# A change to a kernel

A Trainium2 kernel in raw Bass. Each change is traced through the code before it is run; then its result is given, and at the end why.

## The inputs

From the reference program:

~~~python
kernel_name = 'mk_prb_d1_jaxref_r8_53a8ca'
_drawn_inputs = setup_inputs
def setup_inputs(seed: int=0):
    np.random.seed(seed)
    _w = jnp.asarray
    def _L0_attn_setup():
        import math
        import jax, jax.numpy as jnp
        import numpy as np
        B, T, C, H = (1, 512, 128, 16)
        HD = C // H
        def get_slopes(n):
            def pow2(n):
                start = 2 ** (-2 ** (-(math.log2(n) - 3)))
                return [start * start ** i for i in range(n)]
            if math.log2(n).is_integer():
                return pow2(n)
            cp2 = 2 ** math.floor(math.log2(n))
            return pow2(cp2) + get_slopes(2 * cp2)[0::2][:n - cp2]
        key = jax.random.key(seed)
        ks = jax.random.split(key, 5)
        x = jax.random.normal(ks[0], (B, T, C), dtype=jnp.float32)
        mk = lambda k: 0.02 * jax.random.normal(k, (C, C), dtype=jnp.float32)
        return {'x': x, 'Wq': mk(ks[1]), 'bq': jnp.zeros((C,), jnp.float32), 'Wk': mk(ks[2]), 'bk': jnp.zeros((C,), jnp.float32), 'Wv': mk(ks[3]), 'bv': jnp.zeros((C,), jnp.float32), 'Wo': 0.02 / math.sqrt(24) * jax.random.normal(ks[4], (C, C), dtype=jnp.float32), 'bo': jnp.zeros((C,), jnp.float32)}
    _L0_attn_in = _L0_attn_setup()
    def _L0_ffn_setup():
        import jax, jax.numpy as jnp
        import numpy as np
        D_MODEL = 128
        HIDDEN = 512
        NUM_EXPERTS = 8
        TOP_K = 2
        DEPTH = 12
        DEPTH_SCALE = 1.0 / np.sqrt(DEPTH)
        key = jax.random.key(seed)
        k_x, k_r, k_g, k_u, k_d = jax.random.split(key, 5)
        s_in = 1.0 / np.sqrt(D_MODEL)
        s_hid = 1.0 / np.sqrt(HIDDEN)
        return {'x': jax.random.normal(k_x, (2, 256, D_MODEL), dtype=jnp.float32), 'Wr': jax.random.normal(k_r, (D_MODEL, NUM_EXPERTS), dtype=jnp.float32) * s_in, 'Wg': jax.random.normal(k_g, (NUM_EXPERTS, D_MODEL, HIDDEN), dtype=jnp.float32) * s_in, 'Wu': jax.random.normal(k_u, (NUM_EXPERTS, D_MODEL, HIDDEN), dtype=jnp.float32) * s_in, 'Wd': jax.random.normal(k_d, (NUM_EXPERTS, HIDDEN, D_MODEL), dtype=jnp.float32) * s_hid}
    _L0_ffn_in = _L0_ffn_setup()
    _d = {'L0_attn_x': _L0_attn_in['x'], 'L0_attn_Wq': _L0_attn_in['Wq'], 'L0_attn_bq': _L0_attn_in['bq'], 'L0_attn_Wk': _L0_attn_in['Wk'], 'L0_attn_bk': _L0_attn_in['bk'], 'L0_attn_Wv': _L0_attn_in['Wv'], 'L0_attn_bv': _L0_attn_in['bv'], 'L0_attn_Wo': _L0_attn_in['Wo'], 'L0_attn_bo': _L0_attn_in['bo'], 'L0_ffn_Wr': _L0_ffn_in['Wr'], 'L0_ffn_Wg': _L0_ffn_in['Wg'], 'L0_ffn_Wu': _L0_ffn_in['Wu'], 'L0_ffn_Wd': _L0_ffn_in['Wd']}
    _x0 = _d['L0_attn_x']
    _d['L0_attn_x'] = jax.random.normal(jax.random.fold_in(jax.random.key(seed), 1), (4, 1024, 128), dtype=_x0.dtype)
    del _x0
    return _d
def setup_inputs(seed=0):
    import zlib
    import numpy as np
    out = dict(_drawn_inputs(seed))
    spreads = {'L0_attn_bq': (0.0, 0.8),
     'L0_attn_bk': (0.0, 0.8),
     'L0_attn_bv': (0.0, 0.8),
     'L0_attn_bo': (0.0, 0.1)}
    factors = {'L0_attn_Wq': 8.0, 'L0_attn_Wk': 8.0, 'L0_attn_Wv': 8.0, 'L0_attn_Wo': 8.0}
    for name, (base, spread) in spreads.items():
        noise = np.random.default_rng([zlib.crc32(name.encode()), seed]).standard_normal(out[name].shape)
        drawn = base * np.exp(spread * noise) if base else spread * noise
        out[name] = jnp.asarray(drawn.astype(out[name].dtype))
    for name, factor in factors.items():
        out[name] = (out[name] * factor).astype(out[name].dtype)
    return out
~~~

## The kernel

This version passes the check below. Parts that the changes do not touch are left out, as marked.

~~~python
import numpy as np
import concourse.bass as bass
from concourse import mybir
from contextlib import ExitStack
fp32 = mybir.dt.float32
bf16 = mybir.dt.bfloat16
i32 = mybir.dt.int32
u32 = mybir.dt.uint32
u16 = mybir.dt.uint16
ALU = mybir.AluOpType
ACT = mybir.ActivationFunctionType
AX = mybir.AxisListType
P = 128
B, T, C = 4, 1024, 128
H, HD = 16, 8
N = B * T
NT = N // P
BT = T // P
HG = 4
NHG = H // HG
G = B * NHG
HALF = T // 2
QT = HALF // P
PARTS = 3
SPLIT = PARTS * PARTS * HD
ROW_ONE = SPLIT
ROW_ZERO = ROW_ONE + PARTS
ROW_MAX = 99
ROWS = ROW_MAX + PARTS
STEP = 5
STEPS = (P - 1) // STEP
ROWS_DIAG = ROWS + STEPS
E, TOPK, HID = 8, 2, 512
HC = HID // P
SLOT_TILES = N * TOPK // P + E
ROW = C + 2
PAD = 8
NEG = -3.0e38
EPS = 1e-5
DEPTH_SCALE = 1.0 / np.sqrt(12)
UNITS = 12
SEQ0 = UNITS * HG + 1
SEQ = UNITS * HG + 2
class Count:
    def __init__(self, c, i=None, a=0):
        self.c, self.i, self.a = c, i, a
    def __add__(self, k):
        return Count(self.c + k, self.i, self.a)
    def __mul__(self, k):
        return Count(self.c * k, self.i, self.a * k)
    def __floordiv__(self, k):
        assert self.a % k == 0
        return Count(self.c // k, self.i, self.a // k)
    def __mod__(self, k):
        assert self.a % k == 0
        return self.c % k
    def v(self):
        return self.c if self.i is None else self.i * self.a + self.c
def max_unit(u):
    if u < 4:
        return u, 0, P * (u + 1), True
    if u < 8:
        return u, 0, HALF, False
    return u - 4, 1, P * (u - 7), True
def prob_unit(u):
    if u < 4:
        return 0, u, P * u, True
    if u < 8:
        return 1, u - 4, 0, False
    return 1, u - 4, P * (u - 8), True
def truncated_parts(a):
    parts, rest = [], a.astype(np.float32)
    for _ in range(PARTS):
        bits = rest.view(np.uint32) & np.uint32(0xFFFF0000)
        parts.append((bits >> 16).astype(np.uint16))
        rest = rest - bits.view(np.float32)
    return parts
def constants(nc):
# ... lines 79 to 83 left out
    alibi = np.tile(parts, (B, 1, 1, 1))
# ... lines 85 to 94 left out
    before = np.where(i[:, None] < i[None, :], 0x3F80, 0).astype(np.uint16)
# ... lines 96 to 100 left out
def build(nc, x, Wq, bq, Wk, bk, Wv, bv, Wo, bo, Wr, Wg, Wu, Wd, out):
    alibi, eye, causal, before, fixed_q, fixed_k = [t.ap() for t in constants(nc)]
    q_split = nc.dram_tensor("q_split", [G, HG, (2 * PARTS - 1) * HD, T], bf16).ap()
    k_split = nc.dram_tensor("k_split", [G, HG, PARTS * HD, T], bf16).ap()
    slots = nc.dram_tensor("slots", [SLOT_TILES * P, ROW], fp32).ap()
    routed = nc.dram_tensor("routed", [N * TOPK + PAD * P, C], fp32).ap()
    ctx = ExitStack()
    with ctx:
        def sb(name, shape, dt=fp32):
            return ctx.enter_context(nc.sbuf_tensor(name, shape, dt))
        def sem(name):
            return ctx.enter_context(nc.semaphore(name))
        def sems(name, n=2):
            return [sem(f"{name}{i}") for i in range(n)]
        ps = ctx.enter_context(nc.psum_tensor("ps", [P, 8, HALF], fp32))
# ... lines 116 to 118 left out
        weights = sb("weights", [P, E * 3 * HID])
        wg_sb = weights[:, 0:E * HID]
        wu_sb = weights[:, E * HID:2 * E * HID]
        wd_sb = weights[:, 2 * E * HID:3 * E * HID]
# ... lines 123 to 137 left out
        ident = sb("ident", [P, P])
# ... lines 139 to 157 left out
        ex = sb("ex", [P, 6, E])
        exi = sb("exi", [P, 2, E], i32)
        eidx = sb("eidx", [P, NT * E])
        meta = sb("meta", [P, NT, TOPK, 3])
        tile_no = sb("tile_no", [1, SLOT_TILES])
        owner = sb("owner", [1, SLOT_TILES * E])
        owner_f = sb("owner_f", [1, SLOT_TILES])
        owner_i = sb("owner_i", [1, SLOT_TILES], i32)
        stage = [sb(f"stage{i}", [P, ROW]) for i in range(2)]
        stage_idx = [sb(f"stage_idx{i}", [P, 1], u32) for i in range(2)]
        padrow = sb("padrow", [P, PAD, ROW])
        row_in = [sb(f"row_in{i}", [P, ROW]) for i in range(4)]
        row_t = [sb(f"row_t{i}", [P, P]) for i in range(2)]
        gate = [sb(f"gate{i}", [P, HID]) for i in range(2)]
        hid = [sb(f"hid{i}", [P, HID]) for i in range(2)]
        hid_t = [sb(f"hid_t{i}", [P, HID]) for i in range(2)]
        y_out = [sb(f"y_out{i}", [P, C]) for i in range(2)]
        y_idx = [sb(f"y_idx{i}", [P, 1], u32) for i in range(4)]
        heads = ot
        at_sb = hid
        xres = gate
        xbo = hid_t
        yres = [prob_sb[:, i * 2 * HALF:(i + 1) * 2 * HALF] for i in range(2)]
        fin = [prob_sb[:, (4 + i) * HALF:(5 + i) * HALF] for i in range(2)]
        s_const, s_bias, s_fixed, s_ones, s_pad, s_padded, s_iota = [sem("s_" + n) for n in (
            "const", "bias", "fixed", "ones", "pad", "padded", "iota")]
        s_x, s_rest, s_part2, s_part3, s_split = [sems("s_" + n) for n in ("x", "rest", "part2", "part3", "split")]
        s_xc, s_sq, s_var, s_std, s_ln, s_xn, s_xt_ps, s_xt, s_qk_ps, s_qk, s_v_ps, s_v, s_lg_ps, s_lg = [
            sem("s_" + n) for n in ("xc", "sq", "var", "std", "ln", "xn", "xt_ps", "xt", "qk_ps", "qk", "v_ps", "v",
                                    "lg_ps", "lg")]
        s_rt, s_gap, s_gap_exp, s_mask, s_count, s_meta, s_owner, s_weights = [sem("s_" + n) for n in (
            "rt", "gap", "gap_exp", "mask", "count", "meta", "owner", "weights")]
        s_load = [sems(f"s_load{i}_") for i in range(2)]
        s_chunk = sem("s_chunk")
        s_read = sem("s_read")
        s_mx = sem("s_mx")
        s_mpart = sem("s_mpart")
        s_mt = sem("s_mt")
        s_mrow = sems("s_mrow")
        s_score = sem("s_score")
        s_exp = sem("s_exp")
        s_causal = sem("s_causal")
        s_vcopy = sem("s_vcopy")
        s_pv = sem("s_pv")
        s_ocopy = sem("s_ocopy")
        s_ot = sem("s_ot")
        s_rden = sem("s_rden")
        s_norm = sem("s_norm")
        s_staged = sem("s_staged")
        s_scatter = sems("s_scatter")
        s_heads, s_at_ps, s_at, s_wo, s_xbo, s_res = [sem("s_" + n) for n in ("heads", "at_ps", "at", "wo", "xbo", "res")]
        s_xres = sems("s_xres")
        s_row = sems("s_row", 4)
        s_row_ps, s_row_t, s_gate_ps, s_up_ps, s_gate, s_hid, s_hid_ps, s_hid_t, s_y_ps, s_y, s_yidx = [
            sem("s_" + n) for n in ("row_ps", "row_t", "gate_ps", "up_ps", "gate", "hid", "hid_ps", "hid_t", "y_ps",
                                    "y", "yidx")]
        s_routed = sems("s_routed")
        s_yres = sems("s_yres")
        s_acc, s_fin = sem("s_acc"), sem("s_fin")
        s_out = sems("s_out")
        block = ctx.enter_context(nc.Block())
        CONST = 12 * 16
        GROUP_LOAD = 7 * 16
        def wait_apart(eng, waited, count):
            eng.wait_ge(waited, count.v())
            if count.i is not None:
                eng.nop(nofuse=True)
        def loop_of_groups(eng, step, last):
            with eng.Fori(0, last // 2) as i:
                for k in range(2):
                    step(Count(1 + k, i, 2))
        def loop_of_slots(eng, step):
            for s in range(4):
                step(Count(s))
            with eng.Fori(0, SLOT_TILES // 4 - 2) as i:
                for k in range(4):
                    step(Count(4 + k, i, 4))
            for s in range(SLOT_TILES - 4, SLOT_TILES):
                step(Count(s))
        def turn0(g):
            return g * SEQ + SEQ0
        def chunk_turn(u, h):
            return HG * u + h + (u >= 1) + (u >= 5)
        MT1_TURN, MT0_TURN = HG, 5 * HG + 1
        @block.sync
        def _(sp):
            for b in range(2):
                sp.dma_start(xb[b].rearrange("p (j c) -> p j c", c=C),
                             x[b].rearrange("(j p) c -> p j c", p=P)).then_inc(s_x[b], 16)
            for dst, src in ((ident[:, :], eye), (wq_sb[:, :], Wq), (wk_sb[:, :], Wk), (wv_sb[:, :], Wv),
                             (wo_sb[:, :], Wo), (wr_sb[:, :], Wr), (before_sb[:, :].bitcast(u16), before),
                             (causal_sb[:, :], causal),
# ... lines 250 to 254 left out
            def next_tokens(b):
                sp.wait_ge(s_xc, b - 1)
                sp.dma_start(xb[b % 2].rearrange("p (j c) -> p j c", c=C),
                             x[b].rearrange("(j p) c -> p j c", p=P)).then_inc(s_x[b % 2], 16)
# ... lines 259 to 279 left out
            def load(g, hf):
                par = g % 2
                gi = g.v()
                lo = hf * HALF
                done = s_load[par][hf]
                for i in range(PARTS):
                    rows = slice(i * PARTS * HD, (i + 1) * PARTS * HD)
                    sp.dma_start(qs[par][rows, hf, :, :],
                                 q_split[bass.ds(gi, 1), :, i * HD:(i + PARTS) * HD, lo:lo + HALF]
                                 .rearrange("g h r t -> r (g h) t")).then_inc(done, 16)
                    sp.dma_start(ks[par][rows, hf, :, :],
                                 k_split[bass.ds(gi, 1), :, :, lo:lo + HALF]
                                 .rearrange("g h r t -> r (g h) t")).then_inc(done, 16)
                sp.dma_start(ks[par][ROW_ONE:ROW_ZERO, hf, :, :].bitcast(u16),
                             alibi[bass.ds(gi, 1), :, :, lo:lo + HALF]
                             .rearrange("g i h t -> i (g h) t")).then_inc(done, 16)
            def place_maxima(g, hf):
                sp.wait_ge(s_mt, (g * 2 + (hf + 1)).v())
                for i in range(PARTS):
                    dst = qs[g % 2][ROW_MAX + i:ROW_MAX + i + 1, hf, :, :].rearrange("p h t -> p (h t)")
                    sp.dma_start(dst.rearrange("p (m t) -> p m t", t=P), mt[hf][:, i, :]).then_inc(s_mrow[hf], 16)
            sp.wait_ge(s_fixed, 4 * 16)
            for g in range(2):
                for hf in range(2):
                    load(Count(g), hf)
            place_maxima(Count(0), 0)
            def step(g, loads=True, maxima=True):
                place_maxima(g, 1)
                if maxima:
                    place_maxima(g + 1, 0)
                if loads:
                    sp.wait_ge(s_score, (g * 24 + 16).v())
                    load(g + 2, 0)
                    sp.wait_ge(s_score, (g * 24 + 24).v())
                    load(g + 2, 1)
            step(Count(0))
            loop_of_groups(sp, step, G - 4)
            sp.wait_ge(s_lg_ps, B)
            for e in range(E):
                sp.dma_start(wg_sb[:, e * HID:(e + 1) * HID], Wg[e]).then_inc(s_weights, 16)
                sp.dma_start(wu_sb[:, e * HID:(e + 1) * HID], Wu[e]).then_inc(s_weights, 16)
                sp.dma_start(wd_sb[:, e * HID:(e + 1) * HID].rearrange("p (j c) -> p j c", c=C),
                             Wd[e].rearrange("(j p) c -> p j c", p=P)).then_inc(s_weights, 16)
            step(Count(G - 3))
            step(Count(G - 2), loads=False)
            step(Count(G - 1), loads=False, maxima=False)
            for n in range(NT // QT):
                if n >= 2:
                    sp.wait_ge(s_xbo, n - 1)
                b, hf = divmod(n, 2)
                sp.dma_start(xres[n % 2][:, :].rearrange("p (j c) -> p j c", c=C),
                             x[b, hf * HALF:(hf + 1) * HALF].rearrange("(j p) c -> p j c", p=P)
                             ).then_inc(s_xres[n % 2], 16)
            sp.wait_ge(s_padded, 16 * (SLOT_TILES // PAD))
            for r in range(TOPK):
                sp.wait_ge(s_scatter[r], 16 * NT)
            def rows(s):
                if s.a or s.c >= 4:
                    sp.wait_ge(s_y, (s + -3).v())
                    sp.wait_ge(s_yidx, (s + -3).v())
                at = s.v() * P if s.a == 0 else s.i * (s.a * P) + s.c * P
                sp.dma_start(row_in[s % 4][:, :], slots[bass.ds(at, P), :]).then_inc(s_row[s % 4], 16)
            for s in range(4):
                rows(Count(s))
            with sp.Fori(1, SLOT_TILES // 4) as i:
                for k in range(4):
                    rows(Count(k, i, 4))
            for r in range(TOPK):
                sp.wait_ge(s_routed[r], 16 * (SLOT_TILES // 2))
            for n in range(NT // QT):
                if n >= 2:
# ... lines 351 to 355 left out
        def _(pool):
            nc.gpsimd.memset(padrow[:, :, :], 0.0).then_inc(s_pad, 1)
            pool.wait_ge(s_pad, 1)
            nc.gpsimd.iota(padrow[:, :, C + 1], pattern=[[P, PAD]], base=N * TOPK, channel_multiplier=1,
                           allow_small_or_imprecise_dtypes=True).then_inc(s_pad, 1)
            nc.gpsimd.memset(ones_bf[:, :], 1.0).then_inc(s_ones, 1)
            for i in range(2):
# ... lines 363 to 366 left out
            nc.gpsimd.iota(eidx[:, :], pattern=[[0, NT], [1, E]], base=0, channel_multiplier=0,
                           allow_small_or_imprecise_dtypes=True).then_inc(s_iota, 1)
            nc.gpsimd.iota(tile_no[:, :], pattern=[[1, SLOT_TILES]], base=0, channel_multiplier=0,
                           allow_small_or_imprecise_dtypes=True).then_inc(s_iota, 1)
            nc.gpsimd.iota(meta[:, :, :, 1], pattern=[[TOPK * P, NT], [1, TOPK]], base=0, channel_multiplier=TOPK,
                           allow_small_or_imprecise_dtypes=True).then_inc(s_iota, 1)
            for b in range(B):
                parts = split[b % 2][:, 1]
# ... lines 375 to 382 left out
            def copy_values(g):
                gi = g.v()
                at = gi * (BT * HG * HD)
                nc.gpsimd.tensor_copy(vs[g % 2][:, :, :, 0:HD].rearrange("p j c d -> p (j c) d"),
                                      vall[:, bass.ds(at, BT * HG * HD)].rearrange("p (m d) -> p m d", d=HD)
                                      ).then_inc(s_vcopy, 1)
            pool.wait_ge(s_v, 2 * B)
            copy_values(Count(0))
            pool.wait_ge(s_meta, 1)
            pool.wait_ge(s_padded, 16 * (SLOT_TILES // PAD))
            def scatter(g, k, r):
                n = g * 2 + k
                gi = g.v()
                if g.a or n.c >= 1:
                    wait_apart(pool, s_scatter[r], n * 16)
                nc.gpsimd.tensor_copy(stage[r][:, 0:C], xn[:, bass.ds(gi * (2 * C) + k * C, C)]).then_inc(s_staged, 1)
                mine = meta[:, bass.ds(gi * 2 + k, 1), r, :].rearrange("p a m -> p (a m)")
                nc.gpsimd.tensor_copy(stage[r][:, C:ROW], mine[:, 0:2]).then_inc(s_staged, 1)
                nc.gpsimd.tensor_copy(stage_idx[r][:, :], mine[:, 2:3]).then_inc(s_staged, 1)
                wait_apart(pool, s_staged, n * 6 + (3 * r + 3))
                pool.indirect_dma_start(slots[:, :], bass.IndirectOffsetOnAxis(ap=stage_idx[r][:, :], axis=0),
                                        stage[r][:, :], None).then_inc(s_scatter[r], 16)
            def step(g, values=True):
                if values:
                    if g.a or g.c:
                        wait_apart(pool, s_pv, g * UNITS)
                    copy_values(g + 1)
                diagonal = 0
                for u in range(UNITS):
                    if prob_unit(u)[3]:
                        diagonal += 1
                        wait_apart(pool, s_exp, g * 24 + (2 * u + 2))
                        first = prob[u % 2][:, :, 0:P]
                        nc.gpsimd.affine_select(out=first, in_=first, compare_op=ALU.is_ge, fill=0.0, base=0,
                                                pattern=[[0, HG], [1, P]], channel_multiplier=-1).then_inc(s_causal, 1)
                    elif u == 4:
                        for k in range(2):
                            for r in range(TOPK):
                                scatter(g, k, r)
# ... lines 422 to 424 left out
            for n in range(NT // QT):
                pool.wait_ge(s_xres[n % 2], 16 * (n // 2 + 1))
                if n >= 2:
                    pool.wait_ge(s_res, n - 1)
                nc.gpsimd.tensor_tensor(xbo[n % 2][:, :].rearrange("p (j c) -> p j c", c=C),
                                        xres[n % 2][:, :].rearrange("p (j c) -> p j c", c=C),
                                        bo_row[:, :].unsqueeze(1).to_broadcast([P, QT, C]), ALU.add).then_inc(s_xbo, 1)
            def put(s):
                pool.wait_ge(s_yidx, (s + 1).v())
                wait_apart(pool, s_y, s + 1)
                pool.indirect_dma_start(routed[:, :], bass.IndirectOffsetOnAxis(ap=y_idx[s % 4][:, :], axis=0),
                                        y_out[s % 2][:, :], None).then_inc(s_routed[s % 2], 16)
            loop_of_slots(pool, put)
        @block.scalar
        def _(act):
# ... lines 440 to 442 left out
            def norm(b):
                act.wait_ge(s_xc, b + 1)
                if b:
                    act.wait_ge(s_var, b)
                nc.scalar.activation(sq, xn[:, b * T:(b + 1) * T], ACT.Square).then_inc(s_sq, 1)
                act.wait_ge(s_var, b + 1)
                if b:
                    act.wait_ge(s_xn, b)
                nc.scalar.activation(stat[:, 2, :], stat[:, 1, :], ACT.Sqrt).then_inc(s_std, 1)
# ... lines 452 to 473 left out
            def take_out(g, hf):
                act.wait_ge(s_pv, (g * UNITS + (4 if hf == 0 else UNITS)).v())
                nc.scalar.copy(ot[hf][:, :], ps[:, 6 + hf, :]).then_inc(s_ocopy, 1)
            def step(g):
                for u in range(UNITS):
                    q0 = prob_unit(u)[2]
                    n = HALF - q0
                    if g.a or g.c or u >= 2:
                        act.wait_ge(s_pv, (g * UNITS + (u - 1)).v())
                    for pair in range(2):
                        act.wait_ge(s_score, (g * 24 + (2 * u + pair + 1)).v())
                        nc.scalar.activation(prob[u % 2][:, 2 * pair:2 * pair + 2, 0:n],
                                             ps[:, 2 * pair:2 * pair + 2, 0:n], ACT.Exp).then_inc(s_exp, 1)
                    if u == 0 and (g.a or g.c):
                        take_out(g + -1, 1)
                    if u == 4:
                        take_out(g, 0)
            step(Count(0))
            loop_of_groups(act, step, G - 2)
            step(Count(G - 1))
            take_out(Count(G - 1), 1)
            for n in range(NT // QT):
                act.wait_ge(s_at_ps, n + 1)
                if n >= 2:
                    act.wait_ge(s_wo, n - 1)
                nc.scalar.copy(at_sb[n % 2][:, :], ps[:, n % 2, :]).then_inc(s_at, 1)
            def copy_row(s):
                act.wait_ge(s_row_ps, (s + 1).v())
                nc.scalar.copy(row_t[s % 2][:, :], ps[:, 4 + s % 2, 0:P]).then_inc(s_row_t, 1)
            def silu(s):
                act.wait_ge(s_gate_ps, (s + 1).v())
                if s.a or s.c >= 2:
                    act.wait_ge(s_hid, (s + -1).v())
                nc.scalar.activation(gate[s % 2][:, :], ps[:, s % 2, :], ACT.Silu).then_inc(s_gate, 1)
            def weigh(s):
                act.wait_ge(s_y_ps, (s + 1).v())
                if s.a or s.c >= 2:
                    act.wait_ge(s_routed[s % 2], (s // 2 * 16).v())
                nc.scalar.activation(y_out[s % 2][:, :], ps[:, 4 + s % 2, P:2 * P], ACT.Copy,
                                     scale=row_in[s % 4][:, C:C + 1]).then_inc(s_y, 1)
            act.wait_ge(s_res, NT // QT)
            copy_row(Count(0))
            silu(Count(0))
            copy_row(Count(1))
            def expert(s):
                peeled = not s.a
                if not peeled or s.c + 1 < SLOT_TILES:
                    silu(s + 1)
                if not peeled or s.c >= 1:
                    weigh(s + -1)
                if not peeled or s.c + 2 < SLOT_TILES:
                    copy_row(s + 2)
            loop_of_slots(act, expert)
            weigh(Count(SLOT_TILES - 1))
            for n in range(NT // QT):
                act.wait_ge(s_fin, n + 1)
                b, hf = divmod(n, 2)
                act.dma_start(out[b, hf * HALF:(hf + 1) * HALF].rearrange("(j p) c -> p j c", p=P),
                              fin[n % 2].rearrange("p (j c) -> p j c", c=C)).then_inc(s_out[n % 2], 16)
            for i in range(2):
                act.wait_ge(s_out[i], 16 * (NT // QT // 2))
        @block.vector
        def _(dve):
            chain = [0]
            def link(ins):
                chain[0] += 1
                ins.then_inc(s_ln, 1)
                dve.wait_ge(s_ln, chain[0])
            inv, var, std, r, t = [stat[:, i, :] for i in range(5)]
            def col(a):
                return a.unsqueeze(2).to_broadcast([P, BT, C])
            def tiles(a):
                return a.rearrange("p (j c) -> p j c", c=C)
# ... lines 547 to 563 left out
            def split_queries(b):
                parts = split[b % 2][:, 0]
                dve.wait_ge(s_qk, 4 * b + 2)
                nc.vector.tensor_tensor(rest[0], full[0], parts[:, 0, :], ALU.subtract).then_inc(s_rest[0], 1)
                dve.wait_ge(s_rest[0], b + 1)
                nc.vector.tensor_copy(parts[:, 1, :], rest[0]).then_inc(s_part2[0], 1)
                dve.wait_ge(s_part2[0], b + 1)
                nc.vector.tensor_tensor(parts[:, 2, :], rest[0], parts[:, 1, :], ALU.subtract).then_inc(s_part3[0], 1)
            def values(b):
                dve.wait_ge(s_v_ps, b + 1)
                dst = vall[:, b * T:(b + 1) * T].rearrange("p (g j c) -> p j g c", g=NHG, j=BT)
                for i in range(2):
                    for j in range(4):
                        last = nc.vector.tensor_tensor(
                            dst[:, 4 * i + j],
                            ps[:, 6 + i, j * P:(j + 1) * P].rearrange("p (g c) -> p g c", g=NHG),
                            bv_row[:, :].rearrange("p (g c) -> p g c", g=NHG), ALU.add)
                    last.then_inc(s_v, 1)
                dve.wait_ge(s_lg_ps, b + 1)
                nc.vector.tensor_copy(logits[:, b * BT * E:(b + 1) * BT * E], ps[:, 0, 0:BT * E]).then_inc(s_lg, 1)
# ... lines 584 to 590 left out
            def by_token(a):
                return a.rearrange("p (n e) -> p n e", e=E)
            def over_e(a):
                return a.unsqueeze(2).to_broadcast([P, NT, E])
# ... lines 595 to 599 left out
            def top(values, best, pick):
                link(nc.vector.tensor_reduce(best, values, AX.X, ALU.max))
                link(nc.vector.tensor_tensor(hit, values, over_e(best), ALU.is_equal))
                link(nc.vector.scalar_tensor_tensor(work, hit, -float(E), ei, ALU.mult, ALU.add))
                link(nc.vector.tensor_reduce(idx, work, AX.X, ALU.min))
                link(nc.vector.tensor_scalar(idx, idx, float(E), None, ALU.add))
                link(nc.vector.tensor_tensor(pick, ei, over_e(idx), ALU.is_equal))
# ... lines 607 to 638 left out
            for k, pick in enumerate((pick1, pick2)):
                link(nc.vector.tensor_tensor(work, pick, pos, ALU.mult))
                last = nc.vector.tensor_reduce(meta[:, :, k, 2], work, AX.X, ALU.add)
                if k == 0:
                    link(last)
            last.then_inc(s_meta, 1)
            own = owner[:, :].rearrange("p (n e) -> p n e", e=E)
            link(nc.vector.tensor_tensor(own, ex[0:1, 2, :].unsqueeze(1).to_broadcast([1, SLOT_TILES, E]),
                                         tile_no[:, :].unsqueeze(2).to_broadcast([1, SLOT_TILES, E]), ALU.is_le))
            link(nc.vector.tensor_reduce(owner_f[:, :], own, AX.X, ALU.add))
            nc.vector.tensor_scalar(owner_i[:, :], owner_f[:, :], float(E - 1), None, ALU.min).then_inc(s_owner, 1)
            def read_chunk(g, turn, u, h):
                qt, kh, n, diagonal = max_unit(u)
# ... lines 652 to 665 left out
            def join_maxima(g, turn):
                dve.wait_ge(s_read, turn.v())
                nc.vector.tensor_tensor(mx_all[:, :], mx[:, 1, :], mx_late[:, :], ALU.max).then_inc(s_mx, 1)
# ... lines 669 to 683 left out
            def divide(g, hf):
                dve.wait_ge(s_ot, (g * 2 + (hf + 1)).v())
                src = ps[:, 6 + hf, :].rearrange("p (m w) -> p m w", w=32)
                nc.vector.reciprocal(rden[:, hf, :], src[:, :, HD]).then_inc(s_rden, 1)
                dve.wait_ge(s_rden, (g * 2 + (hf + 1)).v())
                at = g.v() * (BT * HG * HD) + hf * P
                nc.vector.tensor_tensor(attn[:, bass.ds(at, P)].rearrange("p (m d) -> p m d", d=HD),
                                        src[:, :, 0:HD],
                                        rden[:, hf, :].unsqueeze(2).to_broadcast([P, HG * QT, HD]),
                                        ALU.mult).then_inc(s_norm, 1)
# ... lines 694 to 697 left out
            split_maxima(Count(0), 0, Count(UNITS * HG))
            def step(g, ahead=True):
                turn = turn0(g)
                for u in range(UNITS):
                    if ahead:
                        for h in range(HG):
                            read_chunk(g + 1, turn + chunk_turn(u, h), u, h)
                    if u == 0:
                        split_maxima(g, 1, turn + (MT1_TURN if ahead else 0))
                    if u == 2 and (g.a or g.c):
                        divide(g + -1, 1)
                    if u == 4 and ahead:
                        split_maxima(g + 1, 0, turn + MT0_TURN)
                    if u == 6:
                        divide(g, 0)
                if ahead:
                    join_maxima(g + 1, turn + SEQ)
            step(Count(0))
            loop_of_groups(dve, step, G - 2)
            step(Count(G - 1), ahead=False)
            divide(Count(G - 1), 1)
            for r in range(TOPK):
                dve.wait_ge(s_scatter[r], 16 * NT)
            dve.wait_ge(s_norm, 2 * G)
            def gather_heads(n):
                b, hf = divmod(n, 2)
                if n >= 2:
                    dve.wait_ge(s_at_ps, n - 1)
                src = attn[:, b * T:(b + 1) * T].rearrange("p (g j c) -> p j g c", g=NHG, j=BT)
                dst = heads[n % 2][:, :].rearrange("p (j g c) -> p j g c", j=QT, g=NHG)
                nc.vector.tensor_copy(dst, src[:, hf * QT:(hf + 1) * QT]).then_inc(s_heads, 1)
            gather_heads(0)
            for n in range(NT // QT):
                if n + 1 < NT // QT:
                    gather_heads(n + 1)
                dve.wait_ge(s_wo, n + 1)
                dve.wait_ge(s_xbo, n + 1)
                nc.vector.tensor_tensor(xn[:, n * HALF:(n + 1) * HALF], ps[:, 2 + n % 2, :], xbo[n % 2][:, :],
                                        ALU.add).then_inc(s_res, 1)
            def multiply(s):
                dve.wait_ge(s_gate, (s + 1).v())
                dve.wait_ge(s_up_ps, (s + 1).v())
                if s.a or s.c >= 2:
                    dve.wait_ge(s_hid_ps, (s + -1).v())
                nc.vector.tensor_tensor(hid[s % 2][:, :], ps[:, 2 + s % 2, :], gate[s % 2][:, :],
                                        ALU.mult).then_inc(s_hid, 1)
            def expert(s):
                peeled = not s.a
                if not peeled or s.c + 1 < SLOT_TILES:
                    multiply(s + 1)
                dve.wait_ge(s_hid_ps, (s + 1).v())
                if not peeled or s.c >= 2:
                    dve.wait_ge(s_y_ps, (s + -1).v())
                nc.vector.tensor_copy(hid_t[s % 2][:, :], ps[:, 6 + s % 2, :]).then_inc(s_hid_t, 1)
                dve.wait_ge(s_row[s % 4], (s // 4 * 16 + 16).v())
                if not peeled or s.c >= 4:
                    dve.wait_ge(s_routed[s % 2], (s // 2 * 16 + -16).v())
                nc.vector.tensor_copy(y_idx[s % 4][:, :], row_in[s % 4][:, C + 1:C + 2]).then_inc(s_yidx, 1)
            multiply(Count(0))
            loop_of_slots(dve, expert)
            for n in range(NT // QT):
                dve.wait_ge(s_yres[n % 2], 16 * (n // 2 + 1))
                y = yres[n % 2].rearrange("p (j r c) -> p j r c", r=TOPK, c=C)
                mine = tiles(xn[:, n * HALF:(n + 1) * HALF])
                nc.vector.tensor_tensor(mine, mine, y[:, :, 0, :], ALU.add).then_inc(s_acc, 1)
                dve.wait_ge(s_acc, n + 1)
                if n >= 2:
                    dve.wait_ge(s_out[n % 2], 16 * (n // 2))
                nc.vector.tensor_tensor(tiles(fin[n % 2]), mine, y[:, :, 1, :], ALU.add).then_inc(s_fin, 1)
        @block.tensor
        def _(pe):
            pe.wait_ge(s_const, CONST)
            for b in range(B):
                pe.wait_ge(s_xn, b + 1)
# ... lines 772 to 774 left out
                for j in range(BT):
                    last = nc.tensor.transpose(ps[:, j // 4, (j % 4) * P:(j % 4 + 1) * P],
                                               xn[:, b * T + j * C:b * T + (j + 1) * C], ident[:, :])
                    if j % 4 == 3:
                        last.then_inc(s_xt_ps, 1)
                pe.wait_ge(s_xt, 2 * b + 2)
                for s, w in enumerate((wq_sb, wk_sb)):
                    if b:
                        pe.wait_ge(s_qk, 4 * (b - 1) + 2 * s + 2)
                    for i in range(2):
                        last = nc.tensor.matmul(ps[:, 2 + 2 * s + i, :], w[:, :],
                                                xt[b % 2][:, i * HALF:(i + 1) * HALF], start=True, stop=True)
                    last.then_inc(s_qk_ps, 1)
                if b:
                    pe.wait_ge(s_v, 2 * b)
                for j in range(BT):
                    last = nc.tensor.matmul(ps[:, 6 + j // 4, (j % 4) * P:(j % 4 + 1) * P],
                                            xt[b % 2][:, j * P:(j + 1) * P], wv_sb[:, :], start=True, stop=True)
                last.then_inc(s_v_ps, 1)
                for j in range(BT):
                    last = nc.tensor.matmul(ps[:, 0, j * E:(j + 1) * E], xt[b % 2][:, j * P:(j + 1) * P],
                                            wr_sb[:, :], start=True, stop=True)
                last.then_inc(s_lg_ps, 1)
            pe.wait_ge(s_mask, 1)
            pe.wait_ge(s_ones, 1)
# ... lines 800 to 802 left out
            def chunk(g, turn, u, h):
                qt, kh, n, _ = max_unit(u)
                if turn.a or turn.c >= 2:
                    pe.wait_ge(s_read, (turn + -1).v())
                nc.tensor.matmul(ps[:, 4 + turn % 2, 0:n],
                                 qs[g % 2][0:ROW_MAX, qt // QT, h, (qt % QT) * P:(qt % QT + 1) * P],
                                 ks[g % 2][0:ROW_MAX, kh, h, 0:n], start=True, stop=True).then_inc(s_chunk, 1)
            def wait_stacks(g, u):
                if u in (0, 4):
                    pe.wait_ge(s_load[g % 2][u // 4], (g // 2 * GROUP_LOAD + GROUP_LOAD).v())
            def transpose_maxima(src, turn):
                pe.wait_ge(s_read, (turn + -1).v())
                nc.tensor.transpose(ps[0:HG * QT, 4 + turn % 2, 0:P], src, ident[:, :]).then_inc(s_chunk, 1)
            def scores(g, u, pair):
                hf, kt, q0, diagonal = prob_unit(u)
# ... lines 818 to 822 left out
                for h in (2 * pair, 2 * pair + 1):
                    for rows, lo, hi in pieces:
                        if lo < hi:
                            last = nc.tensor.matmul(ps[:, h, lo - q0:hi - q0],
                                                    ks[g % 2][0:rows, kt // QT, h, (kt % QT) * P:(kt % QT + 1) * P],
                                                    qs[g % 2][0:rows, hf, h, lo:hi], start=True, stop=True)
                last.then_inc(s_score, 1)
            def products(g, u, piece):
                hf, kt, q0, diagonal = prob_unit(u)
# ... lines 832 to 849 left out
                if hi == HALF:
                    last.then_inc(s_pv, 1)
            def transpose_result(g, hf):
                pe.wait_ge(s_ocopy, (g * 2 + (hf + 1)).v())
                for j in range(QT):
                    last = nc.tensor.transpose(ps[:, 6 + hf, j * P:(j + 1) * P], ot[hf][:, j * P:(j + 1) * P],
                                               ident[:, :])
                last.then_inc(s_ot, 1)
            pe.wait_ge(s_ones, 5)
            pe.wait_ge(s_fixed, 4 * 16)
# ... lines 860 to 866 left out
            for pair in range(2):
                scores(Count(0), 0, pair)
            def step(g, ahead=True):
                turn = turn0(g)
                for u in range(UNITS):
                    if ahead:
                        wait_stacks(g + 1, u)
                    for pair in range(2):
                        if ahead:
                            chunk(g + 1, turn + chunk_turn(u, pair), u, pair)
                        if u + 1 < UNITS:
                            scores(g, u + 1, pair)
                        elif ahead:
                            scores(g + 1, 0, pair)
                    for piece in range(2):
                        if ahead:
                            chunk(g + 1, turn + chunk_turn(u, 2 + piece), u, 2 + piece)
                        products(g, u, piece)
                    if u == 0:
                        pe.wait_ge(s_mx, (g + 1).v())
                        transpose_maxima(mx_all[:, :], turn + (MT1_TURN if ahead else 0))
                    if u == 2 and (g.a or g.c):
                        transpose_result(g + -1, 1)
                    if u == 4 and ahead:
                        pe.wait_ge(s_read, (turn + (chunk_turn(3, HG - 1) + 1)).v())
                        transpose_maxima(mx[:, 0, :], turn + MT0_TURN)
                    if u == 6:
                        transpose_result(g, 0)
            step(Count(0))
            loop_of_groups(pe, step, G - 2)
            step(Count(G - 1), ahead=False)
            transpose_result(Count(G - 1), 1)
            for n in range(NT // QT):
# ... lines 900 to 904 left out
                for j in range(QT):
                    last = nc.tensor.transpose(ps[:, n % 2, j * P:(j + 1) * P], heads[n % 2][:, j * P:(j + 1) * P],
                                               ident[:, :])
                last.then_inc(s_at_ps, 1)
                pe.wait_ge(s_at, n + 1)
                if n >= 2:
                    pe.wait_ge(s_res, n - 1)
                for j in range(QT):
                    last = nc.tensor.matmul(ps[:, 2 + n % 2, j * P:(j + 1) * P],
                                            at_sb[n % 2][:, j * P:(j + 1) * P], wo_sb[:, :], start=True, stop=True)
                last.then_inc(s_wo, 1)
            pe.wait_ge(s_owner, 1)
            pe.wait_ge(s_weights, 3 * E * 16)
            pe.wait_ge(s_res, NT // QT)
            def expert_of(s):
                return pe.value_load(owner_i[0:1, bass.ds(s.v(), 1)], min_val=0, max_val=E - 1)
            def transpose_row(s):
                pe.wait_ge(s_row[s % 4], (s // 4 * 16 + 16).v())
                if s.a or s.c >= 2:
                    pe.wait_ge(s_row_t, (s + -1).v())
                nc.tensor.transpose(ps[:, 4 + s % 2, 0:P], row_in[s % 4][:, 0:C], ident[:, :]).then_inc(s_row_ps, 1)
            def gate_up(s):
                e = expert_of(s)
                pe.wait_ge(s_row_t, (s + 1).v())
                if s.a or s.c >= 2:
                    pe.wait_ge(s_hid, (s + -1).v())
                nc.tensor.matmul(ps[:, s % 2, :], row_t[s % 2][:, :], wg_sb[:, bass.ds(e * HID, HID)],
                                 start=True, stop=True).then_inc(s_gate_ps, 1)
                nc.tensor.matmul(ps[:, 2 + s % 2, :], row_t[s % 2][:, :], wu_sb[:, bass.ds(e * HID, HID)],
                                 start=True, stop=True).then_inc(s_up_ps, 1)
            def transpose_hidden(s):
                pe.wait_ge(s_hid, (s + 1).v())
                if s.a or s.c >= 2:
                    pe.wait_ge(s_hid_t, (s + -1).v())
                for j in range(HC):
                    last = nc.tensor.transpose(ps[:, 6 + s % 2, j * P:(j + 1) * P],
                                               hid[s % 2][:, j * P:(j + 1) * P], ident[:, :])
                last.then_inc(s_hid_ps, 1)
            def down(s):
                e = expert_of(s)
                pe.wait_ge(s_hid_t, (s + 1).v())
                if s.a or s.c >= 2:
                    pe.wait_ge(s_y, (s + -1).v())
                for j in range(HC):
                    last = nc.tensor.matmul(ps[:, 4 + s % 2, P:2 * P], hid_t[s % 2][:, j * P:(j + 1) * P],
                                            wd_sb[:, bass.ds(e * HID + j * C, C)], start=(j == 0), stop=(j == HC - 1))
                last.then_inc(s_y_ps, 1)
            transpose_row(Count(0))
            gate_up(Count(0))
            transpose_row(Count(1))
            def expert(s):
                peeled = not s.a
                if not peeled or s.c + 1 < SLOT_TILES:
                    gate_up(s + 1)
                transpose_hidden(s)
                if not peeled or s.c >= 1:
                    down(s + -1)
                if not peeled or s.c + 2 < SLOT_TILES:
                    transpose_row(s + 2)
            loop_of_slots(pe, expert)
            down(Count(SLOT_TILES - 1))
_INS = ['L0_attn_x', 'L0_attn_Wq', 'L0_attn_bq', 'L0_attn_Wk', 'L0_attn_bk', 'L0_attn_Wv', 'L0_attn_bv',
        'L0_attn_Wo', 'L0_attn_bo', 'L0_ffn_Wr', 'L0_ffn_Wg', 'L0_ffn_Wu', 'L0_ffn_Wd']
def kernel(**inputs):
    import numpy as _np
    import concourse.bacc as _bacc
    from concourse import mybir as _mybir
    from concourse.bass_utils import run_bass_kernel_spmd as _run
    nc = _bacc.Bacc("TRN2", target_bir_lowering=False, num_devices=1)
    arrays, args = {}, []
    for name in _INS:
        a = _np.ascontiguousarray(inputs[name])
        arrays[f"in_{name}"] = a
        args.append(nc.dram_tensor(f"in_{name}", a.shape, _mybir.dt.from_np(a.dtype), kind="ExternalInput").ap())
    out = nc.dram_tensor("out_0", (B, T, C), _mybir.dt.float32, kind="ExternalOutput").ap()
    build(nc, *args, out)
    r = _run(nc, [arrays], core_ids=[0])
    return r.results[0]["out_0"]
~~~

## The check

Each version is built for the chip and then run in the instruction-level simulator with its race detector on. The run must end, and the outputs must be finite and agree with the reference within bounds. A version can fail by a data race, a semaphore race, a deadlock, NaN or inf, wrong values, a read of memory that it has not written, or a refusal by the build. The simulator fills memory that was never written with NaN and refuses most reads of bytes that still belong to an earlier tile.

## Change 1, to the kernel above

~~~diff
--- before.py
+++ after.py
@@ -170,13 +170,13 @@
         row_t = [sb(f"row_t{i}", [P, P]) for i in range(2)]
         gate = [sb(f"gate{i}", [P, HID]) for i in range(2)]
         hid = [sb(f"hid{i}", [P, HID]) for i in range(2)]
-        hid_t = [sb(f"hid_t{i}", [P, HID]) for i in range(2)]
+        wgu = [sb(f"wgu{i}", [P, 2 * HID]) for i in range(2)]
         y_out = [sb(f"y_out{i}", [P, C]) for i in range(2)]
         y_idx = [sb(f"y_idx{i}", [P, 1], u32) for i in range(4)]
         heads = ot
         at_sb = hid
         xres = gate
-        xbo = hid_t
+        xbo = [w[:, 0:HID] for w in wgu]
         yres = [prob_sb[:, i * 2 * HALF:(i + 1) * 2 * HALF] for i in range(2)]
         fin = [prob_sb[:, (4 + i) * HALF:(5 + i) * HALF] for i in range(2)]
         s_const, s_bias, s_fixed, s_ones, s_pad, s_padded, s_iota = [sem("s_" + n) for n in (
@@ -208,9 +208,8 @@
         s_heads, s_at_ps, s_at, s_wo, s_xbo, s_res = [sem("s_" + n) for n in ("heads", "at_ps", "at", "wo", "xbo", "res")]
         s_xres = sems("s_xres")
         s_row = sems("s_row", 4)
-        s_row_ps, s_row_t, s_gate_ps, s_up_ps, s_gate, s_hid, s_hid_ps, s_hid_t, s_y_ps, s_y, s_yidx = [
-            sem("s_" + n) for n in ("row_ps", "row_t", "gate_ps", "up_ps", "gate", "hid", "hid_ps", "hid_t", "y_ps",
-                                    "y", "yidx")]
+        s_row_ps, s_row_t, s_wgu, s_gate_ps, s_up_ps, s_gate, s_hid, s_y_ps, s_y, s_yidx = [
+            sem("s_" + n) for n in ("row_ps", "row_t", "wgu", "gate_ps", "up_ps", "gate", "hid", "y_ps", "y", "yidx")]
         s_routed = sems("s_routed")
         s_yres = sems("s_yres")
         s_acc, s_fin = sem("s_acc"), sem("s_fin")
@@ -303,23 +302,34 @@
                 for hf in range(2):
                     load(Count(g), hf)
             place_maxima(Count(0), 0)
-            def step(g, loads=True, maxima=True):
+            def expert_weights(g):
+                e = (g + -1).v()
+                at = e * HID
+                sp.dma_start(wg_sb[:, bass.ds(at, HID)],
+                             Wg[bass.ds(e, 1)].rearrange("e c h -> c (e h)")).then_inc(s_weights, 16)
+                sp.dma_start(wu_sb[:, bass.ds(at, HID)],
+                             Wu[bass.ds(e, 1)].rearrange("e c h -> c (e h)")).then_inc(s_weights, 16)
+                sp.dma_start(wd_sb[:, bass.ds(at, HID)].rearrange("p (j c) -> p j c", c=C),
+                             Wd[bass.ds(e, 1)].rearrange("e (j p) c -> p (e j) c", p=P)).then_inc(s_weights, 16)
+            def step(g, loads=True, maxima=True, weights=False):
                 place_maxima(g, 1)
                 if maxima:
                     place_maxima(g + 1, 0)
+                if weights:
+                    expert_weights(g)
                 if loads:
                     sp.wait_ge(s_score, (g * 24 + 16).v())
                     load(g + 2, 0)
                     sp.wait_ge(s_score, (g * 24 + 24).v())
                     load(g + 2, 1)
             step(Count(0))
-            loop_of_groups(sp, step, G - 4)
             sp.wait_ge(s_lg_ps, B)
-            for e in range(E):
-                sp.dma_start(wg_sb[:, e * HID:(e + 1) * HID], Wg[e]).then_inc(s_weights, 16)
-                sp.dma_start(wu_sb[:, e * HID:(e + 1) * HID], Wu[e]).then_inc(s_weights, 16)
-                sp.dma_start(wd_sb[:, e * HID:(e + 1) * HID].rearrange("p (j c) -> p j c", c=C),
-                             Wd[e].rearrange("(j p) c -> p j c", p=P)).then_inc(s_weights, 16)
+            with sp.Fori(0, E // 2) as i:
+                for k in range(2):
+                    step(Count(1 + k, i, 2), weights=True)
+            with sp.Fori(E // 2, (G - 4) // 2) as i:
+                for k in range(2):
+                    step(Count(1 + k, i, 2))
             step(Count(G - 3))
             step(Count(G - 2), loads=False)
             step(Count(G - 1), loads=False, maxima=False)
@@ -509,7 +519,7 @@
                 act.wait_ge(s_y_ps, (s + 1).v())
                 if s.a or s.c >= 2:
                     act.wait_ge(s_routed[s % 2], (s // 2 * 16).v())
-                nc.scalar.activation(y_out[s % 2][:, :], ps[:, 4 + s % 2, P:2 * P], ACT.Copy,
+                nc.scalar.activation(y_out[s % 2][:, :], ps[:, 6 + s % 2, 0:C], ACT.Copy,
                                      scale=row_in[s % 4][:, C:C + 1]).then_inc(s_y, 1)
             act.wait_ge(s_res, NT // QT)
             copy_row(Count(0))
@@ -519,12 +529,10 @@
                 peeled = not s.a
                 if not peeled or s.c + 1 < SLOT_TILES:
                     silu(s + 1)
-                if not peeled or s.c >= 1:
-                    weigh(s + -1)
                 if not peeled or s.c + 2 < SLOT_TILES:
                     copy_row(s + 2)
+                weigh(s)
             loop_of_slots(act, expert)
-            weigh(Count(SLOT_TILES - 1))
             for n in range(NT // QT):
                 act.wait_ge(s_fin, n + 1)
                 b, hf = divmod(n, 2)
@@ -734,26 +742,34 @@
                 dve.wait_ge(s_xbo, n + 1)
                 nc.vector.tensor_tensor(xn[:, n * HALF:(n + 1) * HALF], ps[:, 2 + n % 2, :], xbo[n % 2][:, :],
                                         ALU.add).then_inc(s_res, 1)
+            def copy_weights(s):
+                if s.a or s.c >= 2:
+                    dve.wait_ge(s_up_ps, (s + -1).v())
+                e = dve.value_load(owner_i[0:1, bass.ds(s.v(), 1)], min_val=0, max_val=E - 1)
+                both = weights[:, 0:2 * E * HID].rearrange("p (w x) -> p w x", w=2)
+                nc.vector.tensor_copy(wgu[s % 2].rearrange("p (w x) -> p w x", w=2),
+                                      both[:, :, bass.ds(e * HID, HID)]).then_inc(s_wgu, 1)
             def multiply(s):
                 dve.wait_ge(s_gate, (s + 1).v())
                 dve.wait_ge(s_up_ps, (s + 1).v())
                 if s.a or s.c >= 2:
-                    dve.wait_ge(s_hid_ps, (s + -1).v())
+                    dve.wait_ge(s_y_ps, (s + -1).v())
                 nc.vector.tensor_tensor(hid[s % 2][:, :], ps[:, 2 + s % 2, :], gate[s % 2][:, :],
                                         ALU.mult).then_inc(s_hid, 1)
             def expert(s):
                 peeled = not s.a
-                if not peeled or s.c + 1 < SLOT_TILES:
-                    multiply(s + 1)
-                dve.wait_ge(s_hid_ps, (s + 1).v())
-                if not peeled or s.c >= 2:
-                    dve.wait_ge(s_y_ps, (s + -1).v())
-                nc.vector.tensor_copy(hid_t[s % 2][:, :], ps[:, 6 + s % 2, :]).then_inc(s_hid_t, 1)
+                multiply(s)
+                if not peeled or s.c + 2 < SLOT_TILES:
+                    copy_weights(s + 2)
                 dve.wait_ge(s_row[s % 4], (s // 4 * 16 + 16).v())
                 if not peeled or s.c >= 4:
                     dve.wait_ge(s_routed[s % 2], (s // 2 * 16 + -16).v())
                 nc.vector.tensor_copy(y_idx[s % 4][:, :], row_in[s % 4][:, C + 1:C + 2]).then_inc(s_yidx, 1)
-            multiply(Count(0))
+            dve.wait_ge(s_weights, 3 * E * 16)
+            dve.wait_ge(s_owner, 1)
+            dve.wait_ge(s_res, NT // QT)
+            copy_weights(Count(0))
+            copy_weights(Count(1))
             loop_of_slots(dve, expert)
             for n in range(NT // QT):
                 dve.wait_ge(s_yres[n % 2], 16 * (n // 2 + 1))
@@ -924,29 +940,23 @@
                     pe.wait_ge(s_row_t, (s + -1).v())
                 nc.tensor.transpose(ps[:, 4 + s % 2, 0:P], row_in[s % 4][:, 0:C], ident[:, :]).then_inc(s_row_ps, 1)
             def gate_up(s):
-                e = expert_of(s)
+                pe.wait_ge(s_wgu, (s + 1).v())
                 pe.wait_ge(s_row_t, (s + 1).v())
                 if s.a or s.c >= 2:
                     pe.wait_ge(s_hid, (s + -1).v())
-                nc.tensor.matmul(ps[:, s % 2, :], row_t[s % 2][:, :], wg_sb[:, bass.ds(e * HID, HID)],
-                                 start=True, stop=True).then_inc(s_gate_ps, 1)
-                nc.tensor.matmul(ps[:, 2 + s % 2, :], row_t[s % 2][:, :], wu_sb[:, bass.ds(e * HID, HID)],
-                                 start=True, stop=True).then_inc(s_up_ps, 1)
-            def transpose_hidden(s):
-                pe.wait_ge(s_hid, (s + 1).v())
-                if s.a or s.c >= 2:
-                    pe.wait_ge(s_hid_t, (s + -1).v())
-                for j in range(HC):
-                    last = nc.tensor.transpose(ps[:, 6 + s % 2, j * P:(j + 1) * P],
-                                               hid[s % 2][:, j * P:(j + 1) * P], ident[:, :])
-                last.then_inc(s_hid_ps, 1)
+                for w, done in enumerate((s_gate_ps, s_up_ps)):
+                    for j in range(HC):
+                        at = w * HID + j * P
+                        last = nc.tensor.matmul(ps[:, 2 * w + s % 2, j * P:(j + 1) * P], wgu[s % 2][:, at:at + P],
+                                                row_t[s % 2][:, :], start=True, stop=True)
+                    last.then_inc(done, 1)
             def down(s):
                 e = expert_of(s)
-                pe.wait_ge(s_hid_t, (s + 1).v())
+                pe.wait_ge(s_hid, (s + 1).v())
                 if s.a or s.c >= 2:
                     pe.wait_ge(s_y, (s + -1).v())
                 for j in range(HC):
-                    last = nc.tensor.matmul(ps[:, 4 + s % 2, P:2 * P], hid_t[s % 2][:, j * P:(j + 1) * P],
+                    last = nc.tensor.matmul(ps[:, 6 + s % 2, 0:C], hid[s % 2][:, j * P:(j + 1) * P],
                                             wd_sb[:, bass.ds(e * HID + j * C, C)], start=(j == 0), stop=(j == HC - 1))
                 last.then_inc(s_y_ps, 1)
             transpose_row(Count(0))
@@ -956,13 +966,10 @@
                 peeled = not s.a
                 if not peeled or s.c + 1 < SLOT_TILES:
                     gate_up(s + 1)
-                transpose_hidden(s)
-                if not peeled or s.c >= 1:
-                    down(s + -1)
                 if not peeled or s.c + 2 < SLOT_TILES:
                     transpose_row(s + 2)
+                down(s)
             loop_of_slots(pe, expert)
-            down(Count(SLOT_TILES - 1))
 _INS = ['L0_attn_x', 'L0_attn_Wq', 'L0_attn_bq', 'L0_attn_Wk', 'L0_attn_bk', 'L0_attn_Wv', 'L0_attn_bv',
         'L0_attn_Wo', 'L0_attn_bo', 'L0_ffn_Wr', 'L0_ffn_Wg', 'L0_ffn_Wu', 'L0_ffn_Wd']
 def kernel(**inputs):
~~~

### Trace

**Step 1. The diff in order.**
- Buffers: `hid_t` (two [128,512]) becomes `wgu` (two [128,1024]). `xbo` becomes columns 0:512 of each `wgu`.
- Semaphores: `s_hid_ps` and `s_hid_t` go, `s_wgu` comes.
- Sync: the weight loads move from after group 12 into groups 1 to 8, and the group loop is cut in two.
- Scalar: `weigh` reads banks 6/7, columns 0:128, and runs as `weigh(s)` after `copy_row(s+2)`.
- Vector: `copy_weights` is new. `multiply` waits on `s_y_ps`. The `hid_t` copy goes.
- Tensor: `gate_up` swaps operands, `transpose_hidden` goes, `down` reads `hid` and writes banks 6/7.

**Step 2. Group loop arithmetic.** G = 16. `step(Count(0))` is group 0. `Fori(0, E // 2)` gives i = 0..3 and g = 2i+1+k, so groups 1..8. `Fori(E // 2, (G - 4) // 2)` gives i = 4, 5, so groups 9..12. Groups 13, 14 and 15 follow. Each group runs once. `e = g - 1` runs 0..7, and `at` = 0, 512, ..., 3584. `Wg[bass.ds(e, 1)]` becomes [128,512]. The Wd view becomes [128,4,128], matching `(j c)`. There are 24 DMAs, so `s_weights` ends at 384 = `3 * E * 16`. Both readers wait for that full total, so partial increments mislead nobody.

**Step 3. Can the earlier weight loads overwrite something live?** The lines after `wd_sb` that might alias `weights` are left out. The printed order gives this: the first load, at g=1, follows `sp.wait_ge(s_lg_ps, B)`, so the setup matmuls are complete. It also follows `place_maxima(g, 1)` and `place_maxima(g + 1, 0)`, which wait for `s_mt`. The printed Vector order puts routing before the maxima work. The `load` calls read `q_split` and `k_split`, whose stores must already have landed. Buffers used by every group (`vall`, `attn`, `xn`, the stacks) stay live to group 15 and so could not share bytes with weights loaded at group 12 either. Only setup scratch could share them, and it is finished by group 1. No printed line shows a conflict.

**Step 4. Operand layout of the experts.** `row_t` is [C, tokens]. `nc.tensor.matmul(ps[:, 2 * w + s % 2, ...], wgu[s % 2][:, at:at + P], row_t[s % 2][:, :]...)` computes lhsT.T @ rhs, giving [128 hidden rows of chunk j, tokens]. For w=0, at = 0,128,256,384 (gate, bank s%2). For w=1, at = 512..896 (up, bank 2+s%2). `multiply` keeps the layout. `down` takes `hid[:, j*P:(j+1)*P]` as [hidden, tokens] and `wd_sb` at `e*HID + j*C` as [hidden chunk j, C], producing [tokens, C]. The removed transpose is exactly what the swap replaces. The values agree.

**Step 5. PSUM flags.** Four `start=True` matmuls share one bank. The Trainium skill's PSUM page says each such start clears the written bits of the whole bank, not the data. Each of these is a complete group on its own columns, so nothing is lost. `down` accumulates over j=0..3 alone in bank 6 or 7; the row transposes use 4 and 5, so no other start lands between.

**Step 6. Bank reuse.** Does `gate_up(2)` overwrite bank 0 while it is read? It waits `s_hid >= 1`, so `multiply(0)` is done; that waited for `s_gate >= 1`, hence `silu(0)`. Bank 2 is covered by the same multiply. `down(2)` writes bank 6 after `s_y >= 1`, so `weigh(0)` has read it. `transpose_row(2)` waits `s_row_t >= 1`. For slot 40 the values are `s_hid >= 39`, `s_y >= 39`. At entry, PE's `s_res` wait of 8 puts Vector past every `divide`, and bank 0/1 readers are covered by `s_at`. Each increment sits on the last matmul of its set, and the Trainium skill's TensorE page says matmuls complete in program order.

**Step 7. `wgu` and its first writers.** Pool writes `xbo`; Vector reads it in the residual add. `dve.wait_ge(s_res, NT // QT)` precedes `copy_weights(Count(0))`, so all eight reads are complete. Source bytes: `dve.wait_ge(s_weights, 3 * E * 16)`. `owner_i` is awaited through `s_owner` before `value_load`. The view `both` splits 8192 columns as gate and up, each 4096, and the dynamic slice selects 512 of each: [128,2,512], equal to the destination. Both ends are fp32 SBUF.

Reuse: `copy_weights(2)` waits `s_up_ps >= 1`. The up matmul of slot 0 is issued after its gate matmuls, so both halves of `wgu[0]` have been read. The last copy, slot 71, waits for 70, meaning slot 69. `gate_up(71)` waits `s_wgu >= 72`, and 72 copies are made.

**Step 8. `hid`, `gate`, `row_t`, `y_out`.** `multiply(2)` waits `s_y_ps >= 1`, so `down(0)` has read `hid[0]`. `silu(2)` waits `s_hid >= 1`. `copy_row(2)` follows `transpose_row(2)`, issued after `gate_up(0)` and `gate_up(1)`, so `row_t[0]` is free. `weigh(s)` keeps its `s_routed` wait: at s=2, 16 on semaphore 0, slot 0's scatter. Row loads still wait for `s_y` and `s_yidx` four slots back, which cover the scale and index columns.

**Step 9. Does the new order lock?** Tensor: `gate_up(s+1)`, `transpose_row(s+2)`, `down(s)`. Scalar: `silu(s+1)`, `copy_row(s+2)`, `weigh(s)`. Vector: `multiply(s)`, `copy_weights(s+2)`, index copy.

At s=0, `gate_up(1)` needs `s_wgu` 2 (prologue) and `s_row_t` 2 (prologue `copy_row`). `multiply(0)` needs prologue results. `down(0)` needs `multiply(0)`. At s=40, `gate_up(41)` needs `copy_weights(41)`, made in Vector's slot 39, and `multiply(39)`. `transpose_row(42)` needs row 42, released by `weigh(38)`. `down(40)` needs `multiply(40)`, which needs `silu(40)` from Scalar's slot 39. Every dependence points back. At s=70 `gate_up(71)` is last and the `s+2` calls are skipped; at 71 only `multiply`, `down` and `weigh` remain. The trailing `weigh` and `down` are rightly gone, and 72 increments each are made. No wait on the removed semaphores remains in print.

**Step 10. Space and building.** Growth is 4 KiB per partition; the total cannot be formed from the printed lines. `wgu[s % 2].rearrange` acts on a tensor without a slice first; whether the builder allows that is not shown, and no fault is taken from it. In Sync, the parameter `weights` is local to `step`; Vector uses the outer tensor.

**Step 11. Forecast.** No fault was met. The riskiest new access is the copy into `wgu[s % 2]` while Tensor may read it, closed by `dve.wait_ge(s_up_ps, (s + -1).v())`; the earlier load into `weights` rests on `sp.wait_ge(s_lg_ps, B)` and the `s_mt` waits. The version is expected to pass.

Verdict before the run: it passes the check (chance of passing: 85 in 100).

### Result

The version passed the check.

## Why change 1 passed

A near version failed with a data race:

~~~text
PsumBankConflict: PSUM bank conflict (core 0): Activation READ(ps) and the earlier PE WRITE(ps) both use PSUM bank 4, partitions 0-31, and nothing orders them: the earlier instruction is PE instruction #3561 and engine Activation is only synchronized with PE instructions through #3557.
Prior Instruction I-5315 :  PE Matmult out=[dt.float32@ps_set+2176:[[4096, 128], [1, 128]]] in=[dt.float32@weights_set:R[PE_tmp_5313][[12288, 128], [1, 128]], dt.float32@hid0_set+384:[[512, 128], [1, 128]]] start_tensor_calc=False stop_tensor_calc=True tile_size=(128, 128) tile_position=(0, 0)  update:S[s_y_ps]++1
[cut]
~~~

From that version to this one:

~~~diff
--- before.py
+++ after.py
@@ -520,5 +520,5 @@
                 if s.a or s.c >= 2:
                     act.wait_ge(s_routed[s % 2], (s // 2 * 16).v())
-                nc.scalar.activation(y_out[s % 2][:, :], ps[:, 4 + s % 2, P:2 * P], ACT.Copy,
+                nc.scalar.activation(y_out[s % 2][:, :], ps[:, 6 + s % 2, 0:C], ACT.Copy,
                                      scale=row_in[s % 4][:, C:C + 1]).then_inc(s_y, 1)
             act.wait_ge(s_res, NT // QT)
@@ -957,5 +957,5 @@
                     pe.wait_ge(s_y, (s + -1).v())
                 for j in range(HC):
-                    last = nc.tensor.matmul(ps[:, 4 + s % 2, P:2 * P], hid[s % 2][:, j * P:(j + 1) * P],
+                    last = nc.tensor.matmul(ps[:, 6 + s % 2, 0:C], hid[s % 2][:, j * P:(j + 1) * P],
                                             wd_sb[:, bass.ds(e * HID + j * C, C)], start=(j == 0), stop=(j == HC - 1))
                 last.then_inc(s_y_ps, 1)
~~~

The easiest place to break is PE's new order in `expert(s)`: `gate_up(s + 1)`, `transpose_row(s + 2)`, `down(s)`. Act's `copy_row(s + 2)` waits only for `s_row_ps`, which the transpose increments, so it may read `ps[:, 4 + s % 2, 0:P]` while `down(s)`, issued next, is still writing. The line that keeps this right is `ps[:, 6 + s % 2, 0:C]`, in both `down` and `weigh`.

The near version wrote `ps[:, 4 + s % 2, P:2 * P]`. Its message shows that write: offset 2176 is bank 4 (2048) plus 128, `hid0` plus 384 is chunk j=3, and it updates `s_y_ps`. Act was synchronized only through #3557, against #3561. The reader is only `Activation READ(ps)`; it is likely `copy_row(s + 2)`, since `weigh(s)` waits for `s_y_ps`. Different columns do not help: by the PSUM skill page two engines may not use one bank and quadrant at once, and the message applies the same rule.

The kernel before the change used bank 4 or 5 safely: `down(s)` ran in `expert(s + 1)` after `gate_up(s + 2)`, whose `pe.wait_ge(s_row_t, (s + 1).v())` required `copy_row(s + 2)` to be finished. Within banks 6 and 7, `s_y_ps` and `s_y` order `down` and `weigh`.

The trace in hindsight. The forecast was right. Steps 5 and 6 decided it: `down` has bank 6 or 7 apart from the row transposes in 4 and 5, and `s_y` guards reuse. The trace never asked whether `copy_row(s + 2)` can overlap `down(s)`, the pair the bank move separates; step 11 ranked the `wgu` copy riskiest instead. The code shows that one clause of step 9 is too narrow: at slot 71 not only `multiply`, `down` and `weigh` remain, since Vector's index copy into `y_idx` runs there as well; the conclusion of the step is not affected. Step 3 rested on left-out lines about aliases of `weights`, and step 10 left space and the unsliced `wgu[s % 2].rearrange` open; the pass settles these for the build and the simulator. A chip was not run.

To carry over. When a software-pipelined loop is reordered so that one engine writes a PSUM bank right after another write into that bank, check that the second write waits for the other engine's reader of the first. Disjoint columns of one bank and quadrant do not separate them.
